# The attention-gate modulation row: four-quadrant partial sums on the PE, and the fold and turn to columns with a selector matrix

A Trainium2 kernel in raw Bass, reviewed for correctness before it was run.

## The reference

~~~python
import numpy as np
import jax
import jax.numpy as jnp
def _softmax(x, axis=-1):
    return jax.nn.softmax(x, axis=axis)
def _gelu(x):
    return jax.nn.gelu(x, approximate=True)
def _silu(x):
    return jax.nn.silu(x)
def _sigmoid(x):
    return jax.nn.sigmoid(x)
def _layernorm(x, axis=-1, eps=1e-05):
    m = jnp.mean(x, axis=axis, keepdims=True)
    v = jnp.var(x, axis=axis, keepdims=True)
    return (x - m) / jnp.sqrt(v + eps)
def _scatter_add(tgt, idx, src, axis=0):
    return tgt.at[idx].add(src)
def _segment_sum(src, seg, n):
    return jax.ops.segment_sum(src, seg, n)
kernel_name = 'mk_adaln_d1_jaxref_r8_30023c'
def setup_inputs(seed: int=0):
    np.random.seed(seed)
    _w = jnp.asarray
    def _L0_attn_setup():
        import jax, jax.numpy as jnp
        import numpy as np
        from jax import lax
        BLOCK_LEN = 128
        NEG_INF = -1000000000.0
        key = jax.random.key(seed)
        ks = jax.random.split(key, 8)
        N, L, Dm = (2, 1024, 512)
        W, H, dh = (128, 16, 64)
        s = lambda fan: 1.0 / np.sqrt(fan)
        return {'inputs': jax.random.normal(ks[0], (N, L, Dm), jnp.float32), 'conv_w': jax.random.normal(ks[1], (3, Dm, 3 * W), jnp.float32) * s(3 * Dm), 'conv_b': jnp.zeros((3 * W,), jnp.float32), 'wq': jax.random.normal(ks[2], (W, H, dh), jnp.float32) * s(W), 'bq': jnp.zeros((H, dh), jnp.float32), 'wk': jax.random.normal(ks[3], (W, H, dh), jnp.float32) * s(W), 'bk': jnp.zeros((H, dh), jnp.float32), 'wv': jax.random.normal(ks[4], (W, H, dh), jnp.float32) * s(W), 'bv': jnp.zeros((H, dh), jnp.float32), 'wo': jax.random.normal(ks[5], (H, dh, W), jnp.float32) * s(H * dh), 'bo': jnp.zeros((W,), jnp.float32), 'proj_w': jax.random.normal(ks[6], (W, Dm), jnp.float32) * s(W), 'proj_b': jnp.zeros((Dm,), jnp.float32)}
    _L0_attn_in = _L0_attn_setup()
    def _L0_ffn_setup():
        import jax, jax.numpy as jnp
        import numpy as np
        TOP_K = 2
        SCALING = 32.0 / 64.0
        key = jax.random.key(seed)
        ks = jax.random.split(key, 6)
        Bsz, S, Din, Dout, R, E = (4, 256, 512, 512, 64, 16)
        x = jax.random.normal(ks[0], (Bsz, S, Din), dtype=jnp.float32)
        base_w = jax.random.normal(ks[1], (Dout, Din), dtype=jnp.float32) * 0.02
        base_b = jax.random.normal(ks[2], (Dout,), dtype=jnp.float32) * 0.02
        A = jax.random.normal(ks[3], (R, Din), dtype=jnp.float32) * (1.0 / np.sqrt(Din))
        B = jax.random.normal(ks[4], (E, Dout, R), dtype=jnp.float32) * 0.02
        router_w = jax.random.normal(ks[5], (E, Din), dtype=jnp.float32) * 0.02
        return {'x': x, 'base_w': base_w, 'base_b': base_b, 'A': A, 'B': B, 'router_w': router_w}
    _L0_ffn_in = _L0_ffn_setup()
    _L0_c = _w((lambda *s: np.random.randn(*s).astype(np.float32) * 0.05)(2, 512))
    _L0_wmod = _w((lambda *s: np.random.randn(*s).astype(np.float32) * 0.05)(512, 6 * 512) * 512 ** (-0.5))
    _d = {'L0_attn_inputs': _L0_attn_in['inputs'], 'L0_attn_conv_w': _L0_attn_in['conv_w'], 'L0_attn_conv_b': _L0_attn_in['conv_b'], 'L0_attn_wq': _L0_attn_in['wq'], 'L0_attn_bq': _L0_attn_in['bq'], 'L0_attn_wk': _L0_attn_in['wk'], 'L0_attn_bk': _L0_attn_in['bk'], 'L0_attn_wv': _L0_attn_in['wv'], 'L0_attn_bv': _L0_attn_in['bv'], 'L0_attn_wo': _L0_attn_in['wo'], 'L0_attn_bo': _L0_attn_in['bo'], 'L0_attn_proj_w': _L0_attn_in['proj_w'], 'L0_attn_proj_b': _L0_attn_in['proj_b'], 'L0_ffn_base_w': _L0_ffn_in['base_w'], 'L0_ffn_base_b': _L0_ffn_in['base_b'], 'L0_ffn_A': _L0_ffn_in['A'], 'L0_ffn_B': _L0_ffn_in['B'], 'L0_ffn_router_w': _L0_ffn_in['router_w'], 'L0_c': _L0_c, 'L0_wmod': _L0_wmod}
    _x0 = _d['L0_attn_inputs']
    _d['L0_attn_inputs'] = jax.random.normal(jax.random.fold_in(jax.random.key(seed), 1), (2, 1024, 512), dtype=_x0.dtype)
    del _x0
    return _d
def reference(L0_attn_inputs, L0_attn_conv_w, L0_attn_conv_b, L0_attn_wq, L0_attn_bq, L0_attn_wk, L0_attn_bk, L0_attn_wv, L0_attn_bv, L0_attn_wo, L0_attn_bo, L0_attn_proj_w, L0_attn_proj_b, L0_ffn_base_w, L0_ffn_base_b, L0_ffn_A, L0_ffn_B, L0_ffn_router_w, L0_c, L0_wmod):
    def _L0_attn_ref(inputs, conv_w, conv_b, wq, bq, wk, bk, wv, bv, wo, bo, proj_w, proj_b):
        import jax, jax.numpy as jnp
        import numpy as np
        from jax import lax
        BLOCK_LEN = 128
        NEG_INF = -1000000000.0
        N, L, Dm = inputs.shape
        x = lax.conv_general_dilated(inputs, conv_w, window_strides=(1,), padding='SAME', dimension_numbers=('NWC', 'WIO', 'NWC')) + conv_b
        q, k, v = jnp.split(x, 3, axis=-1)
        W_ = q.shape[-1]
        nb = L // BLOCK_LEN
        q = q.reshape(N * nb, BLOCK_LEN, W_)
        k = k.reshape(N * nb, BLOCK_LEN, W_)
        v = v.reshape(N * nb, BLOCK_LEN, W_)
        dh = wq.shape[-1]
        qh = jnp.einsum('btd,dhe->bthe', q, wq) + bq
        kh = jnp.einsum('btd,dhe->bthe', k, wk) + bk
        vh = jnp.einsum('btd,dhe->bthe', v, wv) + bv
        scale = 1.0 / jnp.sqrt(jnp.asarray(dh, qh.dtype))
        scores = jnp.einsum('bqhe,bkhe->bhqk', qh * scale, kh)
        causal = jnp.tril(jnp.ones((BLOCK_LEN, BLOCK_LEN), bool))
        scores = jnp.where(causal, scores, NEG_INF)
        p = jax.nn.softmax(scores, axis=-1)
        o = jnp.einsum('bhqk,bkhe->bqhe', p, vh)
        o = jnp.einsum('bqhe,hed->bqd', o, wo) + bo
        o = o.reshape(N, L, W_)
        return o @ proj_w + proj_b
    def _L0_ffn_ref(x, base_w, base_b, A, B, router_w):
        import jax, jax.numpy as jnp
        import numpy as np
        TOP_K = 2
        SCALING = 32.0 / 64.0
        base_out = jnp.einsum('bsi,oi->bso', x, base_w) + base_b
        res_hidden = jnp.einsum('bsi,ri->bsr', x, A)
        logits = jnp.einsum('bsi,ei->bse', x, router_w)
        probs = jax.nn.softmax(logits, axis=-1)
        topw, topi = jax.lax.top_k(probs, TOP_K)
        topw = topw / (jnp.sum(topw, axis=-1, keepdims=True) + 1e-06)
        num_experts = B.shape[0]
        combine = jnp.sum(jax.nn.one_hot(topi, num_experts, dtype=x.dtype) * topw[..., None], axis=-2)
        delta = jnp.einsum('bse,bsr,eor->bso', combine, res_hidden, B)
        return base_out + delta * SCALING
    x = L0_attn_inputs
    mod = (_silu(L0_c) @ L0_wmod).reshape(L0_c.shape[0], 6, 1, -1)
    sa, ca, ga, sb, cb, gb = (mod[:, 0], mod[:, 1], mod[:, 2], mod[:, 3], mod[:, 4], mod[:, 5])
    ga = (2 * (ga >= 0) - 1) * jnp.maximum(jnp.abs(ga), 0.25)
    gb = (2 * (gb >= 0) - 1) * jnp.maximum(jnp.abs(gb), 0.25)
    h = _layernorm(x, axis=-1) * (1 + ca) + sa
    x = x + ga * _L0_attn_ref(h, L0_attn_conv_w, L0_attn_conv_b, L0_attn_wq, L0_attn_bq, L0_attn_wk, L0_attn_bk, L0_attn_wv, L0_attn_bv, L0_attn_wo, L0_attn_bo, L0_attn_proj_w, L0_attn_proj_b)
    h = _layernorm(x, axis=-1) * (1 + cb) + sb
    x = x + gb * _L0_ffn_ref(h, L0_ffn_base_w, L0_ffn_base_b, L0_ffn_A, L0_ffn_B, L0_ffn_router_w)
    return x
_drawn_inputs = setup_inputs
def setup_inputs(seed=0):
    import zlib
    import numpy as np
    out = dict(_drawn_inputs(seed))
    spreads = {'L0_attn_conv_b': (0.0, 0.302),
     'L0_attn_bq': (0.0, 0.8),
     'L0_attn_bk': (0.0, 0.8),
     'L0_attn_bv': (0.0, 0.324),
     'L0_attn_bo': (0.0, 0.328),
     'L0_attn_proj_b': (0.0, 0.311)}
    factors = {'L0_ffn_base_b': 8.0, 'L0_ffn_A': 4.006, 'L0_ffn_B': 4.011, 'L0_ffn_router_w': 4.258}
    for name, (base, spread) in spreads.items():
        noise = np.random.default_rng([zlib.crc32(name.encode()), seed]).standard_normal(out[name].shape)
        drawn = base * np.exp(spread * noise) if base else spread * noise
        out[name] = jnp.asarray(drawn.astype(out[name].dtype))
    for name, factor in factors.items():
        out[name] = (out[name] * factor).astype(out[name].dtype)
    return out
~~~

## The kernel before

This version passed the check below.

Parts that the change does not touch are left out, as marked.

~~~python
from contextlib import ExitStack
import concourse.bass as bass
from concourse import mybir
ALU = mybir.AluOpType
ACT = mybir.ActivationFunctionType
AX = mybir.AxisListType
F32 = mybir.dt.float32
F16 = mybir.dt.float16
BF16 = mybir.dt.bfloat16
U32 = mybir.dt.uint32
P = 128
EPS = 1e-5
NEG = -1e9
HI, LO = 0, 1
PASSES = [(HI, HI), (HI, LO), (LO, HI)]
H_SCALE, CW_SCALE = 2.0 ** -3, 2.0 ** 3
QK_SCALE = 2.0 ** 2
V_SCALE, WO_SCALE, PJ_SCALE = 2.0 ** 3, 2.0 ** 4, 2.0 ** 4
ATT_SCALE = V_SCALE * WO_SCALE
P_SCALE = 2.0 ** 10
FFN_SCALE = 2.0 ** 6
class Tally:
# ... lines 23 to 27 left out
def bass_adaln_block(nc, x, cw_in, pw_in, wo_in, pj_in, bsw_in, btw_in, ar_in, small_in, pb_in, bb_in, wmod_in,
                     out, sizes):
    NB, L, D = x.shape
    TAPS, W, H, DH, E, R = sizes
    HE = H * DH
    DC = D // P
    NC = HE // P
    CH = 2 * P
    NCH = NB * L // CH
    CPB = L // CH
    ER = E * R // P
    ARW = R + E
    STEPS = TAPS * DC * 3
    HALF = NC // 2
    S_SCALE = DH ** -0.5 / QK_SCALE ** 2
    assert W == P and D == 4 * P and 2 * DH == P and 2 * R == P and NC == 8 and CH == 2 * P
    SCHEDULE = """
# ... lines 45 to 106 left out
    W_USE = uses({"pv": 1, "wo": 1})
    F_USE = uses({"fb": 1})
    M_USE = uses({"row": 1, "cols": 1, "pick": 1, "bias": 1, "vb": 1, "fbias": 1, "lb": 1})
    SP_USE = uses({"sp": 1})
    O_USE = uses({"pv": 1})
    SC_USE = uses({"s": 1})
    X_USE = uses({"pr": 1})
# ... lines 114 to 118 left out
    CHI_USE = uses({"qk": 2, "v": 1})
    N_MOD = len(M_USE)
    QUAD = 32
    N_CONST, N_IDENT, N_WARM = 12, 3, 15
    C_COND = 3 + 3 * NC + 1
    H_DONE = [2 * j + (2 if j == NCH - 1 else 1) for j in range(NCH)]
    OWN, HW = 16, 288
    xin = x.rearrange("n (c b p) d -> (n c) p b d", p=P, b=2)
    xout = out.rearrange("n (c b p) d -> (n c) p b d", p=P, b=2)
    with ExitStack() as ctx:
        def sem(name):
            return ctx.enter_context(nc.semaphore(name))
        def psum(name):
            return ctx.enter_context(nc.psum_tensor(name, [P, 512], F32))
        SLAB = 53200
        slab = ctx.enter_context(nc.sbuf_tensor("slab", [P, SLAB], F32))
# ... lines 135 to 144 left out
        cw = put("cw", [P, 3, 2, DC, TAPS, P], F16)
        pw = put("pw", [P, 3, 2, HE], F16)
        wow = put("wow", [P, 2, NC, W], F16)
        pjw = put("pjw", [P, NB, 2, D], F16)
        bsw = put("bsw", [P, 2, DC, D], F16)
        btw = put("btw", [P, 2, ER, D], F16)
# ... lines 151 to 156 left out
        qk16 = put("qk16", [P, 2, 2 * NC, CH], F16)
        v16 = put("v16", [P, 2, 2, 2, HE], F16)
        middle = place[0]
        prob = put("prob", [P, 2, 8, P], F32)
# ... lines 161 to 169 left out
        G = put("G", [P, E, R], F32)
        gT = put("gT", [P, 2, 2, ER, P], F16)
        ob = put("ob", [P, 2, D], F32)
        ffn_end = place[0]
        gaPB = put("gaPB", [P, NB, D], F32)
        gb_at = place[0]
        gbB = put("gbB", [P, NB, D], F32)
        gbBB = put("gbBB", [P, NB, D], F32)
        gb_end = place[0]
        raw_at = place[0]
        raw = put("raw", [P, 3 * D], F32)
        raw_end = place[0]
        lrb = put("lrb", [P, NB, ARW], F32)
        cbias = put("cbias", [P, 3, 3, NB], F32)
        ident16 = put("ident16", [P, P], BF16)
        mask = put("mask", [P, 2, P], BF16)
        ident = put("ident", [P, P], F32)
        gate = put("gate", [P, 2, DC, NB], F32)
        tmpcol = put("tmpcol", [P, 2, DC, NB], F32)
        sel = ident[:].rearrange("p (q i) -> p q i", q=4)[:, :, 0:NB]
        selsum = put("selsum", [P, NB], F32)
        silw = put("silw", [P, DC, QUAD], F32)
        shift = put("shift", [P, DC, QUAD], F32)
        iota = put("iota", [P, E], F32)
        half = put("half", [P, 2], F32)
        modT = put("modT", [P, 2, DC, NB], F32)
        small = put("small", [P, 3 + 3 * NC + 1 + DC * NB], F32)
        bqk = put("bqk", [P, 2 * NC], F32)
        bv16 = put("bv16", [P, 2, NC], F16)
        bofs = put("bofs", [P, 1], F32)
        silT = put("silT", [P, 3, DC * NB], F32)
        st = put("st", [P, 2, 6], F32)
        mv = put("mv", [P, 2, 2], F32)
        rs = put("rs", [P, 3, 2], F32)
        st2 = put("st2", [P, 2, 6], F32)
        mv2 = put("mv2", [P, 2, 2], F32)
        rs2 = put("rs2", [P, 3, 2], F32)
        nm = put("nm", [P, 2, 8], F32)
        nms = put("nms", [P, 2, 8], F32)
        rsum = put("rsum", [P, 2, 8], F32)
        rinv = put("rinv", [P, 2, 8], F32)
        g_at = place[0]
        g16 = put("g16", [P, 2, ER * P], F16)
        g_end = place[0]
        lr = put("lr", [P, 2, ARW], F32)
        top = put("top", [P, 2, 8], F32)
        topi = put("topi", [P, 2, 8], U32)
        best = put("best", [P, 2], F32)
        ex = put("ex", [P, 2, E], F32)
        e2 = put("e2", [P, 2, 2], F32)
        zz = put("zz", [P, 3, 2], F32)
        topf = put("topf", [P, 2, 2], F32)
        wt = put("wt", [P, 2, 2], F32)
        oh = put("oh", [P, 2, 2, E], F32)
        cmb = put("cmb", [P, 2, E], F32)
        assert place[0] <= nc.sbuf_base, place[0] - nc.sbuf_base
        def overlay(at, end, *parts):
            place[0] = at
            made = [put(*part) for part in parts]
            assert place[0] <= end, (place[0], end)
            return made
        everything = place[0]
        cw_raw, pw_raw, ga_row = overlay(early, middle, ("cw_raw", [P, 3, DC, TAPS, P], F32),
                                         ("pw_raw", [P, 3, HE], F32), ("ga_row", [QUAD, D], F32))
        pjw_raw, pjt = overlay(g_at, g_end, ("pjw_raw", [P, D], F32), ("pjt", [P, D], F32))
        gaB, = overlay(o_at, ffn_at, ("gaB", [P, NB, D], F32))
        ar_raw, bb_row = overlay(raw_at, raw_end, ("ar_raw", [P, DC, ARW], F32), ("bb_row", [QUAD, D], F32))
        wma, = overlay(middle, ffn_at, ("wma", [P, DC, 3, D], F32))
        wmb, wow_raw = overlay(ffn_at, ffn_end, ("wmb", [P, DC, 3, D], F32), ("wow_raw", [P, NC, W], F32))
        bs_raw, bt_raw, row_cdg, fb_rows = overlay(ffn_at, ffn_end, ("bs_raw", [P, DC, D], F32), ("bt_raw", [P, ER, D], F32),
                                         ("row_cdg", [3 * QUAD, D], F32), ("fb_rows", [P, D], F32))
        row_ab, vb_rows = overlay(gb_at, gb_end, ("row_ab", [2 * QUAD, D], F32), ("vb_rows", [3 * QUAD, TAPS, P], F32))
        place[0] = everything
        S = [[psum(f"S{i}{h}") for h in range(2)] for i in range(1)]
        C = [psum(f"C{i}") for i in range(3)]
        W, F = [psum("W0")], [psum(f"F{i}") for i in range(2)]
        ld = {n: sem("ld_" + n) for n in (
            "small", "wma0", "wma1", "wma2", "wma3", "ga", "cw0", "cw1", "cw2", "pw0", "pw1", "pw2", "wow", "pj", "pb", "wmb", "bb", "bs", "bt0",
            "bt1", "ar", "raw")}
        ld_xa = [sem(f"ld_xa{i}") for i in range(2)]
        ld_xb = [sem(f"ld_xb{i}") for i in range(2)]
        gt_moved = [sem(f"gt_moved{i}") for i in range(2)]
        pt_moved = [sem(f"pt_moved{i}") for i in range(2)]
        out_stored = [sem(f"out_stored{i}") for i in range(2)]
        h2_moved = [sem(f"h2_moved{i}") for i in range(2)]
        c_full, c_done = ([sem(f"{n}{i}") for i in range(len(C))] for n in ("c_full", "c_done"))
        w_full, w_done, f_full, f_done, fb_read, s_full, s_done, m_full, m_done = (
            sem(n) for n in ("w_full", "w_done", "f_full", "f_done", "fb_read", "s_full", "s_done", "m_full", "m_done"))
        sil_exp, sil_done, split_hi, split_lo, pj_prod, pj_hi, pj_lo, bv_done = (
            sem(n) for n in ("sil_exp", "sil_done", "split_hi", "split_lo", "pj_prod", "pj_hi", "pj_lo", "bv_done"))
        t_full, t_hi, t_lo = sem("t_full"), sem("t_hi"), sem("t_lo")
        var_ready, rstd_ready, xn_ready, h_ready = (
            sem(n) for n in ("var_ready", "rstd_ready", "xn_ready", "h_ready"))
        var2_ready, rstd2_ready, xn2_ready, h2_hi, h2_lo, pb_done = (
            sem(n) for n in ("var2_ready", "rstd2_ready", "xn2_ready", "h2_hi", "h2_lo", "pb_done"))
        pool_chain, dve_chain, pool_bias = sem("pool_chain"), sem("dve_chain"), sem("pool_bias")
        cv_hi, c_hi, p_hi, p_lo, ot_hi, att_hi, g_hi, g_lo = (
            sem(n) for n in ("cv_hi", "c_hi", "p_hi", "p_lo", "ot_hi", "att_hi", "g_hi", "g_lo"))
# ... lines 268 to 280 left out
        SPLITS = [conv_split(n, cw_raw[:, n], 0, (ld[f"cw{n}"], 16)) for n in range(3)]
        SPLITS += [([(pw[:, n, HI], pw[:, n, LO], pw_raw[:, n], (QK_SCALE, QK_SCALE, V_SCALE)[n])], (ld[f"pw{n}"], 16))
                   for n in range(3)]
        SPLITS += [([(wow[:, HI], wow[:, LO], wow_raw[:], WO_SCALE)], (ld["wow"], 16)),
# ... lines 285 to 288 left out
        N_FIRST = len(SPLITS)
# ... lines 290 to 295 left out
        M_BANK = {("row", 0, 0): S[0][0], ("cols", 0, 0): W[0], ("vb", 0, 1): F[1], ("pick", 0, 0): S[0][0],
                  ("pick", 0, 1): S[0][1], ("bias", 0, 0): W[0]}
        w_bank = lambda stage: W[W_USE[stage] % len(W)]
        m_bank = lambda stage: M_BANK.get(stage, F[0])
        def m_before(stage):
            return max([0] + [k + 1 for s, k in M_USE.items() if k < M_USE[stage] and m_bank(s) is m_bank(stage)])
        batch = lambda j: j // CPB
        ffn_blocks = lambda j, n: (n,) if j == NCH - 1 else (0, 1)
# ... lines 304 to 308 left out
        LAST = 2 * NCH - 1
        F_BANK = {LAST - 1: S[0][0], LAST: S[0][1]}
# ... lines 311 to 335 left out
        def _(sp):
# ... lines 337 to 344 left out
            for i in range(3):
                sp.dma_start(cw_raw[:, i], cw_in[:, i]).then_inc(ld[f"cw{i}"], 16)
            sp.dma_start(pw_raw[:, 0], pw_in[:, 0]).then_inc(ld["pw0"], 16)
            reload = []
            for stage in ORDER:
# ... lines 350 to 352 left out
                if s == "hs" and (j, n) == (1, 1):
                    for i in range(1, 3):
                        sp.dma_start(pw_raw[:, i], pw_in[:, i]).then_inc(ld[f"pw{i}"], 16)
                    sp.wait_ge(t_full, 4)
                    for i in range(2):
# ... lines 358 to 426 left out
        def _(pool):
            chain = Tally(pool_chain)
            def link(instruction):
                chain.inc(instruction)
                pool.wait_ge(pool_chain, chain.k)
            link(nc.gpsimd.memset(half[:], -0.5))
            link(nc.gpsimd.memset(ident[:], 0.0))
# ... lines 434 to 469 left out
            for stage in ORDER:
# ... lines 471 to 519 left out
                elif s == "rw" and j < NCH - 1:
                    pool.wait_ge(ex_ready, j + 1)
                    link(nc.gpsimd.tensor_scalar(zz[:, 1], zz[:, 0], 1e-6, 1.0, ALU.mult, ALU.add))
                    nc.gpsimd.tensor_tensor(zz[:, 1], zz[:, 1], e2[:, :, 1], ALU.add).then_inc(zz_ready, 1)
                    pool.wait_ge(zi_ready, j + 1)
                    link(nc.gpsimd.tensor_tensor(wt[:], e2[:], zz[:, 2].unsqueeze(2).broadcast_to([P, 2, 2]), ALU.mult))
# ... lines 526 to 542 left out
                elif s == "fl" and 2 * j + n < LAST:
                    pool.wait_ge(f_done, 2 * j + n + 1)
                    pool.wait_ge(pool_bias, 2 * j + n + 1)
                    nc.gpsimd.tensor_tensor(xres(j)[:, n], xres(j)[:, n], ob[:, n], ALU.add).then_inc(x_final, 1)
        @block.scalar
        def _(act):
            act.dma_start(small[:], small_in).then_inc(ld["small"], 16)
            hi = {"c": 0, "pt": 0, "ot": 0, "gt": 0}
            for stage in ORDER:
# ... lines 552 to 632 left out
                elif s == "pv":
                    act.wait_ge(w_full, W_USE[stage] + 1)
                    if j == 0 and n == 0:
                        act.wait_ge(pj_lo, NB)
                        act.wait_ge(pb_done, 1)
                    if j > 0:
# ... lines 639 to 679 left out
        def _(dve):
            chain = Tally(dve_chain)
            def link(instruction):
                chain.inc(instruction)
                dve.wait_ge(dve_chain, chain.k)
            wide = lambda t: t[:].rearrange("p k (i b) -> p k i b", b=NB)
            def repeated(columns):
                pairs = columns.rearrange("p (k b) -> p k b", k=DC)
                return pairs.unsqueeze(2).broadcast_to([P, DC, QUAD // NB, NB])
            def clamp(g, columns):
                a, b = tmpcol[:, 0], tmpcol[:, 1]
# ... lines 691 to 693 left out
                link(nc.vector.tensor_scalar(a, a, 0.25, None, ALU.max))
                return nc.vector.scalar_tensor_tensor(out=g, in0=b, scalar=-1.0, in1=a, op0=ALU.add, op1=ALU.mult)
            for stage in ORDER:
                s, j, n = stage
                if s == "sil":
                    dve.wait_ge(sil_exp, 1)
                    link(nc.vector.tensor_scalar(silT[:, 2], silT[:, 1], 1.0, None, ALU.add))
                    link(nc.vector.reciprocal(silT[:, 1], silT[:, 2]))
                    nc.vector.tensor_tensor(wide(silw), repeated(small[:, C_COND:]), repeated(silT[:, 1]), ALU.mult
                                            ).then_inc(sil_done, 1)
                    nc.vector.tensor_scalar(bqk[:], small[:, 3:3 + 2 * NC], QK_SCALE, None, ALU.mult).then_inc(sil_done, 1)
                    bv = small[:, 3 + 2 * NC:3 + 3 * NC]
                    link(nc.vector.tensor_scalar(bv16[:, HI], bv, V_SCALE, None, ALU.mult))
                    nc.vector.scalar_tensor_tensor(out=bv16[:, LO], in0=bv, scalar=V_SCALE, in1=bv16[:, HI],
                                                   op0=ALU.mult, op1=ALU.subtract).then_inc(bv_done, 1)
                elif s == "na":
                    dve.wait_ge(ld_xa[j % 2], 16 * (j // 2 + 1))
                    for b in range(2):
                        ins = nc.vector.bn_stats(st[:, b], xa[:, j % 2, b])
                    link(ins)
                    for b in range(2):
                        ins = nc.vector.bn_aggr(mv_of(j)[:, b], st[:, b])
                    ins.then_inc(var_ready, 1)
                elif s == "nb":
                    dve.wait_ge(rstd_ready, j + 1)
                    for b in range(2):
                        nc.vector.tensor_scalar(xa[:, j % 2, b], xa[:, j % 2, b], mv_of(j)[:, b, 0:1], rs_of(j)[:, 2, b:b + 1],
                                                ALU.subtract, ALU.mult).then_inc(xn_ready, 1)
                elif s == "hs":
                    dve.wait_ge(t_hi, 2 * j + n + 1)
                    done = t_lo if j < 2 else c_done[bank(C_USE["ht", j, n])[0]]
                    nc.vector.tensor_tensor(turned(LO, j, n), t_bank(j, n)[:].rearrange("p (c q) -> p c q", c=DC),
                                            turned(HI, j, n), ALU.subtract).then_inc(done, 1)
                elif s == "row":
                    dve.wait_ge(m_full, M_USE[stage] + 1)
                    dst = {0: row_ab, 2: ga_row, 3: row_cdg}[n]
                    if n == 3:
                        dve.wait_ge(split_lo, split_by(6))
                    nc.vector.tensor_copy(dst[:], m_bank(stage)[0:dst.shape[0], :]).then_inc(m_done, 1)
                elif s == "cols":
                    dve.wait_ge(m_full, M_USE[stage] + 1)
                    rows = (2, 3, 1)[n]
                    at = m_bank(stage)[:, 0:rows * DC * QUAD].rearrange("p (k m i) -> p m k i", k=DC, m=rows)
                    if n < 2:
                        nc.vector.tensor_scalar(modT[:, n], at[:, 1, :, 0:NB], 1.0, CW_SCALE if n == 0 else FFN_SCALE, ALU.add, ALU.mult)
                        ins = nc.vector.tensor_copy(shift[:], at[:, 0])
                    if n > 0:
                        ins = clamp(gate[:, 2 - n], at[:, rows - 1, :, 0:NB])
                    ins.then_inc(m_done, 1)
                elif s == "vb":
                    dve.wait_ge(m_full, M_USE[stage] + 1)
                    if n == 0:
                        nc.vector.tensor_copy(vb_rows[:].rearrange("p t w -> p (t w)"),
                                              m_bank(stage)[0:3 * QUAD, 0:TAPS * P]).then_inc(m_done, 1)
                    else:
                        tap = lambda t: m_bank(stage)[:, t * 3 * NB:(t + 1) * 3 * NB].rearrange("p (n b) -> p n b", n=3)
                        bias = small[:, 0:3].unsqueeze(2).broadcast_to([P, 3, NB])
                        link(nc.vector.tensor_tensor(cbias[:, :, 0], tap(1), bias, ALU.add))
                        link(nc.vector.tensor_tensor(cbias[:, :, 1], tap(2), cbias[:, :, 0], ALU.add))
                        link(nc.vector.tensor_tensor(cbias[:, :, 2], tap(0), cbias[:, :, 0], ALU.add))
                        nc.vector.tensor_tensor(cbias[:, :, 0], tap(0), cbias[:, :, 1], ALU.add).then_inc(m_done, 1)
                elif s == "fbias":
                    dve.wait_ge(m_full, M_USE[stage] + 1)
                    dve.wait_ge(ld["bb"], 16)
                    nc.vector.tensor_reduce(selsum[:], sel.rearrange("p q b -> p b q"), AX.X, ALU.add)
                    link(nc.vector.tensor_copy(fb_rows[:], m_bank(stage)[:]))
                    nc.vector.tensor_tensor(fb_rows[0:QUAD, :], fb_rows[0:QUAD, :], bb_row[:], ALU.add).then_inc(m_done, 1)
                elif s == "lb":
                    dve.wait_ge(m_full, M_USE[stage] + 1)
                    nc.vector.tensor_copy(lrb[:, n], m_bank(stage)[:, 0:ARW]).then_inc(m_done, 1)
                elif s == "pick":
                    dve.wait_ge(m_full, M_USE[stage] + 1)
                    if n < 2:
                        nc.vector.tensor_copy(gaB[:, n], m_bank(stage)[:]).then_inc(m_done, 1)
                    elif n >= 4:
                        nc.vector.scalar_tensor_tensor(out=gbBB[:, n - 4], in0=m_bank(stage)[:], scalar=FFN_SCALE,
                                                       in1=gbB[:, n - 4], op0=ALU.mult, op1=ALU.mult).then_inc(m_done, 1)
                    else:
                        nc.vector.tensor_scalar(gbB[:, n - 2], m_bank(stage)[:], 1.0 / FFN_SCALE, None, ALU.mult
                                                ).then_inc(m_done, 1)
                elif s == "bias":
                    dve.wait_ge(m_full, M_USE[stage] + 1)
                    nc.vector.scalar_tensor_tensor(out=bofs[:], in0=small[:, C_COND - 1:C_COND], scalar=ATT_SCALE,
                                                   in1=m_bank(stage)[:, 0:1], op0=ALU.mult, op1=ALU.add).then_inc(m_done, 1)
                elif s == "sp":
                    for k, (high, low, src, scale) in enumerate(SPLITS[n][0]):
                        dve.wait_ge(split_hi, split_first(n) + k + 1)
                        nc.vector.scalar_tensor_tensor(out=low, in0=src, scalar=scale, in1=high, op0=ALU.mult,
                                                       op1=ALU.subtract).then_inc(split_lo, 1)
                elif s == "pj":
                    dve.wait_ge(ld["pj"], 16)
                    dve.wait_ge(m_done, M_USE["pick", 0, n] + 1)
                    if n > 0:
                        dve.wait_ge(pj_lo, n)
                    nc.vector.tensor_tensor(pjt[:], pjw_raw[:], gaB[:, n], ALU.mult).then_inc(pj_prod, 1)
# ... lines 789 to 792 left out
                elif s == "c" and n[1] == STEPS - 1:
# ... lines 794 to 797 left out
                    for kind, at, to in spans(j):
                        ins = nc.vector.scalar_tensor_tensor(out=cv[:, n[0], LO, at:to], in0=C[k][:, at:to],
                                                             scalar=cbias[:, n[0], kind, batch(j):batch(j) + 1],
                                                             in1=cv[:, n[0], HI, at:to], op0=ALU.add, op1=ALU.subtract)
                    ins.then_inc(c_done[k], 1)
                elif s == "qk":
                    k, _ = bank(C_USE[stage])
                    dve.wait_ge(c_hi, CHI_USE[stage] + 2)
                    for a in range(2):
                        c = 2 * n + a
                        ins = nc.vector.scalar_tensor_tensor(out=qk16[:, LO, c], in0=C[k][:, a * CH:(a + 1) * CH],
                                                             scalar=bqk[:, c:c + 1], in1=qk16[:, HI, c],
                                                             op0=ALU.add, op1=ALU.subtract)
                    ins.then_inc(c_done[k], 1)
                elif s == "v":
# ... lines 813 to 817 left out
                elif s == "m":
                    i = unit(j, n)
                    dve.wait_ge(s_full, 2 * i + 2)
                    for h in range(2):
                        ins = nc.vector.tensor_reduce(nm[:, i % 2, 4 * h:4 * h + 4],
                                                      S[i % len(S)][h][:].rearrange("p (h k) -> p h k", h=4),
                                                      AX.X, ALU.max, negate=True)
                    ins.then_inc(nm_ready, 1)
                elif s == "ph":
# ... lines 827 to 840 left out
                elif s == "wo":
                    dve.wait_ge(att_hi, j + 1)
                    nc.vector.scalar_tensor_tensor(out=att[:, LO], in0=w_bank(stage)[:, 0:CH], scalar=bofs[:], in1=att[:, HI],
                                                   op0=ALU.add, op1=ALU.subtract).then_inc(w_done, 1)
                elif s == "pr":
                    k, idx = bank(C_USE[stage])
                    dve.wait_ge(xr_biased, 2 * j + n + 1)
                    dve.wait_ge(c_full[k], idx + 1)
                    nc.vector.scalar_tensor_tensor(out=xres(j)[:, n], in0=C[k][:],
                                                   scalar=1.0 / (ATT_SCALE * PJ_SCALE), in1=xres(j)[:, n],
                                                   op0=ALU.mult, op1=ALU.add).then_inc(c_done[k], 1)
                elif s == "l2a":
                    for b in ffn_blocks(j, n):
# ... lines 854 to 871 left out
                elif s == "lr":
# ... lines 873 to 879 left out
                    nc.vector.scalar_tensor_tensor(out=lr[:, cols],
                                                   in0=C[k][:, 0:2 * ARW].rearrange("p (b a) -> p b a", b=2)[:, cols],
                                                   scalar=1.0 / FFN_SCALE,
                                                   in1=lrb[:, batch(j)].unsqueeze(1).broadcast_to([P, 2, ARW])[:, cols],
                                                   op0=ALU.mult, op1=ALU.add).then_inc(c_done[k], 1)
                elif s == "ro":
                    k, idx = bank(C_USE["lr", j, n])
# ... lines 887 to 898 left out
                elif s == "rw" and j == NCH - 1:
                    one = slice(n, n + 1)
                    dve.wait_ge(ex_ready, j + n + 1)
                    link(nc.vector.tensor_scalar(zz[:, 1, one], zz[:, 0, one], 1e-6, 1.0, ALU.mult, ALU.add))
                    link(nc.vector.tensor_tensor(zz[:, 1, one], zz[:, 1, one], e2[:, one, 1], ALU.add))
                    link(nc.vector.reciprocal(zz[:, 2, one], zz[:, 1, one]))
                    link(nc.vector.tensor_scalar(wt[:, n], e2[:, n], zz[:, 2, one], None, ALU.mult))
# ... lines 906 to 909 left out
                    dve.wait_ge(g_ready, 2 * j)
                    nc.vector.tensor_tensor(cmb[:, n], oh[:, 0, n], oh[:, 1, n], ALU.add).then_inc(cmb_last, 1)
                elif s == "rw":
                    dve.wait_ge(zz_ready, j + 1)
# ... lines 914 to 921 left out
                elif s == "fl":
# ... lines 923 to 927 left out
                    if i == LAST:
                        dve.wait_ge(f_done, i + 1)
                        dve.wait_ge(pool_bias, i + 1)
                        nc.vector.tensor_tensor(xres(j)[:, n], xres(j)[:, n], ob[:, n], ALU.add).then_inc(x_last, 1)
        @block.tensor
        def _(pe):
            def passes(dst, stat, mov, first=True, last=True):
                for i, (a, b) in enumerate(PASSES):
                    ins = nc.tensor.matmul(dst, stat(a), mov(b), start=first and i == 0, stop=last and i == 2)
                return ins
            def c_bank(use):
                k, idx = bank(use)
                if idx > 0:
                    pe.wait_ge(c_done[k], idx)
                return k
            def c_wait(use):
                k, idx = bank(use)
                pe.wait_ge(c_done[k], idx + 1)
            pe.wait_ge(pool_chain, N_IDENT)
            for i in range(N_WARM):
                nc.tensor.matmul(F[0][:, 0:P], ident[:], ident[:], start=True, stop=True)
            for stage in ORDER:
                s, j, n = stage
                if s == "ht":
                    pe.wait_ge(pool_chain, N_IDENT)
                    pe.wait_ge(xn_ready, 2 * j + n + 1)
                    if j >= 2:
                        c_bank(C_USE[stage])
                    for c in range(DC):
                        ins = nc.tensor.transpose(t_bank(j, n)[:, c * P:(c + 1) * P], xa[:, j % 2, n, c * P:(c + 1) * P],
                                                  ident[:])
                    ins.then_inc(t_full if j < 2 else c_full[bank(C_USE[stage])[0]], 1)
                elif s in ("row", "rp"):
                    pe.wait_ge(sil_done, 1)
                    if n > 0:
                        pe.wait_ge(ld["ga" if n == 2 else "wmb"], 16)
                    if n > 0 and m_before(stage):
                        pe.wait_ge(m_done, m_before(stage))
                    held = wma if n < 3 else wmb
                    for k in (range(DC) if n > 0 else range(2) if s == "rp" else range(2, DC)):
                        if n == 0:
                            pe.wait_ge(ld[f"wma{k}"], 16)
                        for i, m in enumerate([(0, 1), (), (2,), (0, 1, 2)][n]):
                            ins = nc.tensor.matmul(m_bank(("row", 0, n))[QUAD * i:QUAD * (i + 1), :], silw[:, k, :], held[:, k, m, :],
                                                   start=k == 0, stop=k == DC - 1)
                    if s == "row":
                        ins.then_inc(m_full, 1)
                elif s == "cols":
                    pe.wait_ge(pool_chain, N_IDENT)
                    pe.wait_ge(m_done, max(mod_by(("row", (0, 3, 2)[n])), m_before(stage)))
                    rows = (row_ab, row_cdg, ga_row)[n]
                    r = rows.shape[0]
                    for k in range(DC):
                        ins = nc.tensor.transpose(m_bank(stage)[:, k * r:(k + 1) * r], rows[:, k * P:(k + 1) * P],
                                                  ident[0:r, 0:r])
                    ins.then_inc(m_full, 1)
                elif s == "vb" and n == 0:
                    for i in range(3):
                        pe.wait_ge(ld[f"cw{i}"], 16)
                    pe.wait_ge(m_done, max(M_USE["cols", 0, 0] + 1, m_before(stage)))
                    for c in range(DC):
                        for i in range(3):
                            ins = nc.tensor.matmul(m_bank(stage)[QUAD * i:QUAD * (i + 1), 0:TAPS * P],
                                                   shift[:, c, :], cw_raw[:, i, c].rearrange("p t w -> p (t w)"),
                                                   start=c == 0, stop=c == DC - 1)
                    ins.then_inc(m_full, 1)
                elif s == "vb":
                    pe.wait_ge(m_done, max(M_USE["vb", 0, 0] + 1, m_before(stage)))
                    pe.wait_ge(t_lo, 4)
                    for tap in range(TAPS):
                        ins = nc.tensor.matmul(m_bank(stage)[:, tap * 3 * NB:(tap + 1) * 3 * NB], vb_rows[:, tap, :],
                                               sel[0:3 * QUAD, 0:3], start=True, stop=True)
                    ins.then_inc(m_full, 1)
                elif s == "fbias":
                    pe.wait_ge(ld["bs"], 16)
                    pe.wait_ge(m_done, max(M_USE["cols", 0, 1] + 1, m_before(stage)))
                    for c in range(DC):
                        ins = nc.tensor.matmul(m_bank(stage)[QUAD * c:QUAD * (c + 1), :],
                                               shift[:, c, :], bs_raw[:, c, :], start=True, stop=True)
                    ins.then_inc(m_full, 1)
                elif s == "lb":
                    pe.wait_ge(ld["ar"], 16)
                    pe.wait_ge(m_done, max(M_USE["cols", 0, 1] + 1, m_before(stage)))
                    for c in range(DC):
                        ins = nc.tensor.matmul(m_bank(stage)[:, 0:ARW], shift[:, c, n:n + 1].broadcast_to([P, P]),
                                               ar_raw[:, c, :], start=c == 0, stop=c == DC - 1)
                    ins.then_inc(m_full, 1)
                elif s == "pick":
                    of, b = (("cols", 2), ("cols", 1), ("fbias", 0))[n // 2], n % 2
                    pe.wait_ge(m_done, max(mod_by(of), m_before(stage)))
                    if n < 4:
                        for k in range(DC):
                            ins = nc.tensor.matmul(m_bank(stage)[:, k * P:(k + 1) * P],
                                                   gate[:, n // 2, k, b:b + 1].broadcast_to([P, P]), ident[:],
                                                   start=True, stop=True)
                    else:
                        ins = nc.tensor.matmul(m_bank(stage)[:], selsum[:, b:b + 1].broadcast_to([P, P]), fb_rows[:],
                                               start=True, stop=True)
                    ins.then_inc(m_full, 1)
                elif s == "bias":
# ... lines 1028 to 1030 left out
                    for c in range(NC):
                        ins = passes(m_bank(stage)[:, 0:1], lambda a: wow[:, a, c, :], lambda m: bv16[:, m, c:c + 1],
                                     c == 0, c == NC - 1)
                    ins.then_inc(m_full, 1)
                elif s == "c":
# ... lines 1036 to 1050 left out
                    if step == 2 * 3 * DC and i == 0:
                        pe.wait_ge(h_ready, H_DONE[min(j + 1, NCH - 1)])
                    ins = nc.tensor.matmul(bank_c[:, 0:CH], cw[:, i, a, c, tap, :],
                                           hT[:, j % 2, b, c, OWN - 1 + tap:OWN - 1 + tap + CH],
                                           start=step == 0, stop=step == STEPS - 1)
# ... lines 1056 to 1075 left out
                elif s == "s":
                    b, half_ = n % 2, n // 2
                    i = unit(j, n)
                    if i < len(S):
                        pe.wait_ge(m_done, mod_by(("pick", 0), ("pick", 1)))
                        pe.wait_ge(pool_chain, N_CONST)
                    else:
                        pe.wait_ge(s_done, i - len(S) + 1)
# ... lines 1084 to 1086 left out
                    for h in range(2):
                        for g in range(2):
                            rows = slice(DH * (g ^ h), DH * (g ^ h) + DH)
                            nc.tensor.matmul(S[i % len(S)][h][DH * g:DH * (g + 1), :].rearrange("p (q k) -> p q k", q=4),
                                             ident16[rows, rows], mask[rows, h].unsqueeze(1).broadcast_to([DH, 4, P]),
                                             start=True, stop=False)
                    for q in range(4):
                        c = 4 * half_ + q
                        for m, (hi, lo) in enumerate(PASSES):
                            for h in range(2):
                                of_head = slice(DH * h, DH * (h + 1))
                                ins = nc.tensor.matmul(S[i % len(S)][h][:, q * P:(q + 1) * P], qk16[of_head, hi, c, b * P:(b + 1) * P],
                                                       qk16[of_head, lo, NC + c, b * P:(b + 1) * P],
                                                       start=False, stop=q == 3 and m == 2)
                                if q == 3 and m == 2:
                                    ins.then_inc(s_full, 1)
                elif s == "pv":
# ... lines 1104 to 1110 left out
                    for q in range(4):
                        for m, (hi, lo) in enumerate(PASSES):
                            for h in range(2):
                                of_head = slice((8 * half_ + 2 * q + h) * DH, (8 * half_ + 2 * q + h + 1) * DH)
                                ins = nc.tensor.matmul(w_bank(stage)[DH * h:DH * (h + 1), q * P:(q + 1) * P],
                                                       v16[:, j % 2, hi, b, of_head], pt16[:, i % 2, lo, 4 * h + q, :],
                                                       start=m == 0, stop=m == 2)
# ... lines 1118 to 1162 left out
_ARGS = ["x", "cw", "pw", "wo", "pj", "bsw", "btw", "ar", "small", "pb", "bb", "wmod"]
_OUTS = [((2, 1024, 512), 'float32')]
# ... lines 1165 to 1183 left out
def kernel(**inputs):
# ... lines 1185 to 1195 left out
    for name in _ARGS:
        a = _np.ascontiguousarray(laid[name])
        arrays[f"in_{name}_dram"] = a
        args.append(nc.dram_tensor(f"in_{name}_dram", a.shape, _mybir.dt.from_np(a.dtype), kind="ExternalInput").ap())
    for i, (shape, dtype) in enumerate(_OUTS):
        dt = _mybir.dt.from_np(_np.dtype(dtype))
        args.append(nc.dram_tensor(f"out_{i}_dram", shape, dt, kind="ExternalOutput").ap())
# ... lines 1203 to 1207 left out
~~~

## The change

The attention-gate row was built by four accumulating matmuls that all used one 32-column strip of the PE array. Each of the four contraction chunks now goes to its own quadrant of the bank, so the four matmuls can run side by side. `ga_row` grows to 128 partitions to hold the partial sums. The step that turned the row into columns becomes a matmul against `selsum`, which adds the four quadrants and turns them in one go, so `selsum` is built earlier, just before the row is copied out.

~~~diff
--- before.py
+++ after.py
@@ -229,9 +229,9 @@
             assert place[0] <= end, (place[0], end)
             return made
         everything = place[0]
         cw_raw, pw_raw, ga_row = overlay(early, middle, ("cw_raw", [P, 3, DC, TAPS, P], F32),
-                                         ("pw_raw", [P, 3, HE], F32), ("ga_row", [QUAD, D], F32))
+                                         ("pw_raw", [P, 3, HE], F32), ("ga_row", [P, D], F32))
         pjw_raw, pjt = overlay(g_at, g_end, ("pjw_raw", [P, D], F32), ("pjt", [P, D], F32))
         gaB, = overlay(o_at, ffn_at, ("gaB", [P, NB, D], F32))
         ar_raw, bb_row = overlay(raw_at, raw_end, ("ar_raw", [P, DC, ARW], F32), ("bb_row", [QUAD, D], F32))
         wma, = overlay(middle, ffn_at, ("wma", [P, DC, 3, D], F32))
@@ -726,8 +726,11 @@
                                             turned(HI, j, n), ALU.subtract).then_inc(done, 1)
                 elif s == "row":
                     dve.wait_ge(m_full, M_USE[stage] + 1)
                     dst = {0: row_ab, 2: ga_row, 3: row_cdg}[n]
+                    if n == 2:
+                        dve.wait_ge(pool_chain, N_IDENT)
+                        link(nc.vector.tensor_reduce(selsum[:], sel.rearrange("p q b -> p b q"), AX.X, ALU.add))
                     if n == 3:
                         dve.wait_ge(split_lo, split_by(6))
                     nc.vector.tensor_copy(dst[:], m_bank(stage)[0:dst.shape[0], :]).then_inc(m_done, 1)
                 elif s == "cols":
@@ -754,9 +757,8 @@
                         nc.vector.tensor_tensor(cbias[:, :, 0], tap(0), cbias[:, :, 1], ALU.add).then_inc(m_done, 1)
                 elif s == "fbias":
                     dve.wait_ge(m_full, M_USE[stage] + 1)
                     dve.wait_ge(ld["bb"], 16)
-                    nc.vector.tensor_reduce(selsum[:], sel.rearrange("p q b -> p b q"), AX.X, ALU.add)
                     link(nc.vector.tensor_copy(fb_rows[:], m_bank(stage)[:]))
                     nc.vector.tensor_tensor(fb_rows[0:QUAD, :], fb_rows[0:QUAD, :], bb_row[:], ALU.add).then_inc(m_done, 1)
                 elif s == "lb":
                     dve.wait_ge(m_full, M_USE[stage] + 1)
@@ -966,9 +968,12 @@
                     held = wma if n < 3 else wmb
                     for k in (range(DC) if n > 0 else range(2) if s == "rp" else range(2, DC)):
                         if n == 0:
                             pe.wait_ge(ld[f"wma{k}"], 16)
-                        for i, m in enumerate([(0, 1), (), (2,), (0, 1, 2)][n]):
+                        if n == 2:
+                            ins = nc.tensor.matmul(m_bank(stage)[QUAD * k:QUAD * (k + 1), :], silw[:, k, :], held[:, k, 2, :],
+                                                   start=True, stop=True)
+                        for i, m in enumerate([(0, 1), (), (), (0, 1, 2)][n]):
                             ins = nc.tensor.matmul(m_bank(("row", 0, n))[QUAD * i:QUAD * (i + 1), :], silw[:, k, :], held[:, k, m, :],
                                                    start=k == 0, stop=k == DC - 1)
                     if s == "row":
                         ins.then_inc(m_full, 1)
@@ -977,10 +982,14 @@
                     pe.wait_ge(m_done, max(mod_by(("row", (0, 3, 2)[n])), m_before(stage)))
                     rows = (row_ab, row_cdg, ga_row)[n]
                     r = rows.shape[0]
                     for k in range(DC):
-                        ins = nc.tensor.transpose(m_bank(stage)[:, k * r:(k + 1) * r], rows[:, k * P:(k + 1) * P],
-                                                  ident[0:r, 0:r])
+                        if n == 2:
+                            ins = nc.tensor.matmul(m_bank(stage)[:, k * QUAD:k * QUAD + NB], rows[:, k * P:(k + 1) * P], selsum[:],
+                                                   start=True, stop=True)
+                        else:
+                            ins = nc.tensor.transpose(m_bank(stage)[:, k * r:(k + 1) * r], rows[:, k * P:(k + 1) * P],
+                                                      ident[0:r, 0:r])
                     ins.then_inc(m_full, 1)
                 elif s == "vb" and n == 0:
                     for i in range(3):
                         pe.wait_ge(ld[f"cw{i}"], 16)
~~~

## The check

The check is the build for the chip, then a run in the instruction-level simulator with its race detector on. The run must end, and the outputs must be finite and agree with the reference within bounds. The ways it can end:

A. it passes
B. a data race: two accesses to the same memory (SBUF, PSUM or DRAM) that nothing orders, a PSUM bank conflict among them
C. a semaphore race: a wait that different increments can meet, or an increment or clear that is not ordered with a wait and can change what the wait sees
D. deadlock or hang: instructions wait on each other for ever, whether the build finds the cycle, the simulator stops, or the run times out
E. NaN or inf turns up in an output or on the way
F. wrong values: finite, but they differ from the reference by more than the check allows
G. a read of memory that was never written or still holds another tile's data, or an access out of bounds
H. the build refuses the kernel: no space, an operand or instruction that the hardware rules do not allow, or a check of the builder such as low-precision accumulation
I. the chip stops the program with an error

## The review, before the run

**Values.** `silw` is filled through `wide(silw)` with the two batches repeated across all 32 columns. Partition 32k+i of the bank therefore holds chunk k's partial sum for batch i % 2, and all 128 rows are finite.

`selsum[p, b]` sums `ident[p, 32q+b]` over q, so it is 1 exactly where p % 32 == b. The new matmul gives out[p, b] = Σ_q ga_row[32q+b, kP+p], which is the full contraction, already turned. The other rows are multiplied by 0 and are finite, so no NaN enters. Everything is fp32; only the order of summation changes. The clamp's sign is sensitive only for a gate within rounding of zero, which is very unlikely over 1024 values.

**Columns read in `cols` n=2.** The PE now writes only columns 32k and 32k+1. DVE forms `at` with `rows` = 1, so its index is 32k+i, and takes `[:, rows - 1, :, 0:NB]`. It reads the columns written and no others. The `n < 2` branch that writes `shift` is not taken.

**PSUM bank.** `("row", 0, 2)` and `("cols", 0, 2)` are absent from `M_BANK`, so both use F[0].
- The four row matmuls start at partitions 0, 32, 64 and 96, each with `start=True, stop=True`. The Trainium skill's PSUM page says a start clears bits only in the bank × quadrants written, so they do not disturb each other.
- `fbias` already uses this layout, with one increment on the last matmul.
- The four starts in `cols` share a bank but have disjoint columns, and none accumulates.
- Earlier DVE reads of F[0] are covered by `m_before(stage)`, which works per bank. Widening from one quadrant to four needs no new wait.

**Row loop.** For n=2 the inner tuple is `()`, and `ins` is set by the new branch for each k. `ins.then_inc(m_full, 1)` still fires once. The n=0 tuple, shared with `rp`, and the n=3 tuple are unchanged.

**`selsum`.** It has its own slot outside every overlay. DVE waits `pool_chain` ≥ 3, the same count PE uses before reading `ident`. The reduce is linked, so it has completed before the row copy raises `m_done`. PE's `cols` 2 waits on that count through `mod_by(("row", 2))`. The later readers, `pick` 4 and 5, wait on the `fbias` count.

**Semaphore counts.** `m_full` and `m_done` still rise once per stage. `dve_chain` gains one increment, and `chain.k` follows it. Pool's first three links need nothing from DVE, so the new wait closes no cycle.

**`ga_row` storage.** Per-partition width stays 512 floats, so the overlay assertion is unaffected. The overlay totals 4608+3072+512 = 8192 floats, which is also the size of `qk16` plus `v16`. Partitions 32–127 are newly used. The visible tensors sharing those columns are full-partition and already overlapped partitions 0–31, so the ordering that protected those covers the rest. The copy's source, `[0:dst.shape[0], :]`, becomes 128 rows, all written.

**Hardware rules.** The stationary operand is 128×128 fp32, as in the warm-up, and the moving operand is 128×2. Small moving widths already occur in `vb` and `bias`. Start partition 96 already occurs in `fbias`.

**Least trust.** Moving `selsum` out of `fbias` is safe if `row` 2 precedes `fbias` in the hidden SCHEDULE. The first `s` waits on `pick` 0 and 1, which need `cols` 2 and so `row` 2. `fbias` needs `cols` 1, whose `row` 3 copy waits for the `wow` splits, and `bs_raw` reuses the storage of `wmb`. That makes this order very likely.

Chances: A 0.92, B 0.02, C 0.01, D 0.01, E 0.005, F 0.015, G 0.01, H 0.01, I 0.00.

Forecast: A

## The result

The version passed the check. It also gave the right result on a Trainium2 chip.

## Which parts matter

Each of these was run through the same check:

- the change without its part at lines 730 to 730 (from `if n == 3:`) of the kernel before: read memory that it had not written, or went out of bounds ("RuntimeError: Attempt to read data for sbuf tensor selsum_84 (id: 42) accessed memory that's uninitialized")
- the change without its part at lines 970 to 970 (from `for i, m in enumerate([(0, 1), (), (2,), (0, 1, 2)][n]):`) of the kernel before: read memory that it had not written, or went out of bounds ("RuntimeError: Attempt to read data for psum tensor F0 (id: 7) accessed memory that's partially uninitialized")
- the change without its part at lines 981 to 982 (from `ins = nc.tensor.transpose(m_bank(stage)[:, k * r:(k + 1) * r], rows[:,`) of the kernel before: gave wrong values ("output 0 (2, 1024, 512): relative error 2.547e-01 (under 2e-2 is asked for); farthest at (0, 512, 226): -2.8968093395233154 for -0.6625873446464539")

## Why

**The regrouped sum is the same number.** Partition 32k+i of the bank holds chunk k's partial sum for batch i % 2, because `silw` repeats the two batches over its 32 columns. `selsum[p, b]` is 1 where p % 32 == b and 0 elsewhere. The matmul with `rows[:, k * P:(k + 1) * P]` stationary and `selsum[:]` moving therefore adds the four chunks and turns the row in one step.

DVE reads columns 32k and 32k+1, which are exactly what `k * QUAD:k * QUAD + NB` writes. The run that kept the transpose shows what a mismatch does. With `r` = 128, block k of 128 features lands at columns 128k to 128k+127, while DVE still reads within columns 0 to 127. It then takes four separate partial sums of the first 128 features. Every value is finite and written, and the result is a relative error of 2.547e-01.

**All 128 rows exist before the copy.** The copy's height is `dst.shape[0]`, so enlarging `ga_row` widened it to 128 rows by itself. The new matmul at `QUAD * k:QUAD * (k + 1)` fills all four quadrants. With the old loop only the first quadrant is filled by this stage, and the run stopped on F0 as "partially uninitialized". The warm-up writes only columns 0 to 127 of that bank, which fits the word "partially".

**Every `start=True` is harmless.** The Trainium skill's PSUM page says such a matmul clears status bits, not data, over the bank and the quadrants written. In `row` the four outputs are in different quadrants. In `cols` they share quadrants, but their columns are disjoint and none of them accumulates on what another wrote. Keeping `start=k == 0` in the new `row` matmul would have left three quadrants depending on older bits (not run).

**`selsum` is ready for its earlier reader.** The reduce stands before the copy that raises `m_done`, and `link` waits for its completion. PE's `cols` 2 waits for that count through `mod_by`. The run without this part stopped on "selsum_84" as uninitialized, so a reduce is necessary; the one in `fbias` was gone in that run too, so it does not test where the reduce has to stand. Its place in time is ordered by the copy's increment.

**The new wait cannot block.** DVE first passes `dve.wait_ge(m_full, M_USE[stage] + 1)`. PE raises that count only after its opening `pe.wait_ge(pool_chain, N_IDENT)`. `pool_chain` has therefore reached 3 before DVE asks for it.

**Bank F[0].** The row matmuls wait on `m_before(stage)`, which goes by whole bank, so four quadrants need no more than one did. `cols` 2 overwrites the bank only after the row copy, through the same `m_done` wait.

**What the evidence does not settle.** The drawn `L0_c` has scale 0.05 and `L0_wmod` 0.05/√512, so an attention gate has a spread of about 0.00125, far below the clamp at 0.25. The check therefore sees only the sign of each gate, and a modest error of magnitude would not show. No run drops `link` or the new `pool_chain` wait alone, so whether either is needed is not shown. The stage order that puts `row` 2 before `fbias` lies in lines left out; the pass shows only that the real order works. No run measures speed.

## On a chip

The result states that this version also gave the right result on a Trainium2 chip, so correctness there rests on that run. By the code, each new matmul has `start=True` and does not depend on the status bits that earlier kernels left in PSUM. Whether the four quadrant matmuls really overlap on the chip is shown by nothing here.

## The review in hindsight

The forecast was right. The deciding step was to write out what each partition and column holds: "Partition 32k+i of the bank therefore holds chunk k's partial sum", the definition of `selsum`, and the match between columns written and columns read. The three runs with a part left out fail at the places the review checked: `selsum`'s readiness, the 128 written rows, and the column layout.

Two points were thinner than they looked. "Pool's first three links need nothing from DVE" was stated as fact, although the third link is in lines left out. The visible code closes that point better: PE's opening wait on the same count precedes every `m_full` that DVE has already passed.

The review noted that the clamp is sensitive to sign near zero, but did not work out from the input scales that every gate is clamped, so the check tests signs only. Its doubt about the hidden schedule was fair and was stated as a likelihood.

## What to carry to other kernels

When a partial sum is spread over more partitions, change the producer, the height of the copy and the consumer's column layout together; here, leaving out the producer's part gave an uninitialized read, and leaving out the consumer's gave finite wrong values. When a helper tensor gains an earlier reader, check that its writer has completed before a count that this reader waits for can rise. When matmuls that each carry a start share a PSUM bank, check whether they write different quadrants; where they share one, check that their columns are disjoint and that no later matmul there is meant to add to a sum begun before another's start.
